# A change to a kernel

A Trainium2 kernel in Tile for eight cores. Each change is traced through the code before it is run; then its result is given, and at the end why.

## The inputs

From the reference program:

~~~python
kernel_name = 'mk_xattn_seq_d2_seqx_r8_a01c1d'
~~~

The reference program's inputs, by name, type and shape, before any split over the cores:

~~~text
x: bfloat16 [2, 512, 128]
ctx_768: bfloat16 [2, 154, 96]
L0_xattn_Wq: bfloat16 [128, 128]
L0_xattn_bq: bfloat16 [128]
L0_xattn_Wk: bfloat16 [96, 128]
L0_xattn_bk: bfloat16 [128]
L0_xattn_Wv: bfloat16 [96, 128]
L0_xattn_bv: bfloat16 [128]
L0_xattn_Wo: bfloat16 [128, 128]
L0_xattn_bo: bfloat16 [128]
L0_xattn_ln_g: bfloat16 [128]
L0_xattn_ln_b: bfloat16 [128]
L0_xattn_W1: bfloat16 [128, 512]
L0_xattn_b1: bfloat16 [512]
L0_xattn_W2: bfloat16 [512, 128]
L0_xattn_b2: bfloat16 [128]
L1_xattn_Wq1: bfloat16 [128, 1024]
L1_xattn_Wk1: bfloat16 [128, 1024]
L1_xattn_Wv1: bfloat16 [128, 1024]
L1_xattn_Wo1: bfloat16 [1024, 128]
L1_xattn_bo1: bfloat16 [128]
L1_xattn_Wq2: bfloat16 [128, 1024]
L1_xattn_Wk2: bfloat16 [96, 1024]
L1_xattn_Wv2: bfloat16 [96, 1024]
L1_xattn_Wo2: bfloat16 [1024, 128]
L1_xattn_bo2: bfloat16 [128]
L1_xattn_Wp: bfloat16 [128, 1024]
L1_xattn_bp: bfloat16 [1024]
L1_xattn_Wf: bfloat16 [512, 128]
L1_xattn_bf: bfloat16 [128]
L1_xattn_g1: bfloat16 [128]
L1_xattn_b1: bfloat16 [128]
L1_xattn_g2: bfloat16 [128]
L1_xattn_b2: bfloat16 [128]
L1_xattn_g3: bfloat16 [128]
L1_xattn_b3: bfloat16 [128]
~~~

## The kernel

This version passes the check below. Parts that the changes do not touch are left out, as marked.

~~~python
import numpy as np
import ml_dtypes
from concourse import mybir
import concourse.bass as bass
AF = mybir.ActivationFunctionType
OP = mybir.AluOpType
BF = mybir.dt.bfloat16
F32 = mybir.dt.float32
P = 128
SAFE_LO, SAFE_HI = 1e-30, 1e30
EXPSET = "natural_log_exp_and_others"
GELUSET = "gelu_and_others"
def input_shard_spec():
    return {
        "x": ("core_a", ("core_b", "hbm"), None),
        "ctx_768": ("core_a", None, None),
        "L1_xattn_Wq1": (None, ("core_a", "core_b", "hbm")),
        "L1_xattn_Wk1": (None, ("core_a", "core_b", "hbm")),
        "L1_xattn_Wq2": (None, ("core_b", "hbm")),
        "L1_xattn_Wk2": (None, ("core_b", "hbm")),
        "L1_xattn_Wv2": (None, ("core_b", "hbm")),
    }
def _consts():
    p = np.arange(P)
    bd = (p[:, None] // 32 == p[None, :] // 32).astype(np.float32)
    h = np.arange(16)
    live = (p[:, None] % 32 < 26)
    m0 = ((p[:, None] // 32 == h[None, :] // 4) & live).astype(np.float32)
    m2 = ((p[:, None] // 32 == h[None, :] % 4) & live).astype(np.float32)
    mj = ((p[:, None] // 8) % 4 == np.arange(4)[None, :]).astype(np.float32)
    hm = (p[:, None] // 8 == h[None, :]).astype(np.float32)
    return np.concatenate([bd, m0, m2, mj, hm], axis=1).astype(ml_dtypes.bfloat16)
def _ind4():
    ind4 = np.zeros((4, 4, P))
    for c in range(4):
        ind4[c, c] = 1
    return ind4.reshape(4, 512).astype(ml_dtypes.bfloat16)
def kernel(tc, ins, outs):
# ... lines 39 to 44 left out
    slot0 = nc.tensor.snap((ppid // 4) * 4)
    slotv = nc.vector.snap((nc.vector.partition_id() // 4) * 4)
    slotp = nc.gpsimd.snap((nc.gpsimd.partition_id() // 4) * 4)
    ctab = nc.inline_tensor(_consts(), name="ctab")
    itab = nc.inline_tensor(_ind4(), name="itab")
    with (
# ... lines 51 to 56 left out
        tc.psum_pool(name="po", bufs=2) as po,
        tc.psum_pool(name="pss", bufs=2) as pss,
    ):
        def after(inst, first):
            tc.add_manual_dep(inst.ins, first.ins.name,
                              mybir.DependencyInfo(mybir.DependencyClass.NoSync, mybir.DependencyReason.DATA),
                              reason="order")
        def wt(name, shape, src, eng):
            t = wp.tile(shape, BF, name=name)
            last[0] = eng.dma_start(out=t[:], in_=src)
            return t
        last = [None]
        def row(src, n=1):
            return src[:].rearrange("(a f) -> a f", a=n)
        zero = wp.tile([P, 8], BF, name="zero")
        seen = wp.tile([P, 2, 8], BF, name="seen")
        nc.vector.memset(zero[:], 0.0)
        zf = wp.tile([P, P], BF, name="zf")
        nc.vector.memset(zf[:], 0.0)
        def fill(t, n, prev):
            for _ in range(n):
                if t.dtype == BF:
                    m = nc.tensor.transpose(t, zf[:], zf[:])
                else:
                    m = nc.tensor.matmul(t, lhsT=zf[:], rhs=zf[:], start=True, stop=True)
                if prev is not None:
                    after(m, prev)
            return m
        seent = pm.tile([P, P], F32, tag="m", name="seenp")
        seenp = seent[0:1, 0:1]
        sni = nc.tensor.matmul(seenp, lhsT=zero[:, 0:1], rhs=zero[:, bass.ds(slot0, 1)], start=True, stop=True)
        ident_t = wp.tile([P, P], BF, name="ident")
        nc.vector.memset(ident_t[:], 0.0)
        idi = nc.gpsimd.affine_select(out=ident_t[:], in_=ident_t[:], compare_op=OP.not_equal, fill=1.0, base=0,
                                      pattern=[[-1, P]], channel_multiplier=1)
        ident = ident_t[:]
# ... lines 93 to 95 left out
        vc = wp.tile([P, len(vlist)], BF, name="vc")
        rows = wp.tile([1, 5, P], BF, name="rows")
        rlist = [("bo", L0), ("b2", L0), ("bo1", L1), ("bo2", L1), ("bf", L1)]
        roff = {n: i for i, (n, f) in enumerate(rlist)}
        def vload(n, f, eng):
            i = col[(n, f is L0)]
            last[0] = eng.dma_start(out=vc[:, i:i + 1], in_=f(n)[:].rearrange("(p a) -> p a", a=1))
        def rload(n, f, eng):
            last[0] = eng.dma_start(out=rows[:, roff[n], :], in_=row(f(n)))
        sp, act, gp = nc.sync, nc.scalar, nc.gpsimd
        cx = wt("cx", [77, 2, 96], ins["ctx_768"][0].rearrange("(p two) f -> p two f", two=2), sp)
        x0 = wt("x0", [P, P], ins["x"][0], act)
# ... lines 108 to 110 left out
        vload("bq", L0, act)
        tables = {"last": nc.scalar.preload_act_table_set(EXPSET)}
        after(tables["last"], last[0])
        vload("bv", L0, gp)
        after(last[0], idi)
        wv0 = wt("wv0", [96, P], L0("Wv")[:, :], sp)
        wk2 = wt("wk2", [96, 256], L1("Wk2")[:, :], sp)
        wv2 = wt("wv2", [96, 256], L1("Wv2")[:, :], sp)
        rload("bo", L0, gp)
        wo0 = wt("wo0", [P, P], L0("Wo")[:, :], gp)
        vload("ln_g", L0, gp)
        vload("ln_b", L0, gp)
        b1r = wt("b1r", [4, P], row(L0("b1"), 4), gp)
        ind4 = wt("ind4", [4, 512], itab[:, :], gp)
        rload("b2", L0, gp)
        vload("g1", L1, gp)
        vload("b1", L1, gp)
        gpl = last[0]
        wq2 = wt("wq2", [P, 256], L1("Wq2")[:, :], sp)
        wq1 = wt("wq1", [P, P], L1("Wq1")[:, :], sp)
# ... lines 131 to 133 left out
        wv1 = wt("wv1", [P, 1024], L1("Wv1")[:, :], sp)
        wo1 = wt("wo1", [P, 8, P], L1("Wo1").rearrange("(c p) f -> p c f", p=P), sp)
        rload("bo1", L1, sp)
        vload("g2", L1, sp)
# ... lines 138 to 151 left out
        ones = wp.tile([1, P], BF, name="ones")
        onesc = wp.tile([P, 1], BF, name="onesc")
        nc.vector.memset(onesc[:], 1.0)
        nc.vector.memset(ones[:], 1.0)
        eps = wp.tile([P, 1], F32, name="eps")
        nc.vector.memset(eps[:], 1e-5)
        v0m = ap.tile([P, 16, 9], BF, name="v0m")
        v0l = ap.tile([P, 16, 9], BF, name="v0l")
        vo = ap.tile([P, 16, 65], BF, name="vo")
        ctxT = ap.tile([96, 160], BF, name="ctxT")
        KM, KL, VM, VL, XW = 0, 512, 640, 900, 965
        xco = ap.tile([P, XW], BF, name="xco")
# ... lines 164 to 170 left out
        def misc(shape, dt=F32, nm="m"):
            return pm.tile(shape, dt, tag="m", name=nm)
        def rowbias(ps, n, start, stop):
            nc.tensor.matmul(ps, lhsT=ones[:, 0:ps.shape[0]], rhs=rows[:, roff[n], :], start=start, stop=stop)
        def c_(n, l0=False):
            i = col[(n, l0)]
            return vc[:, i:i + 1]
        nc.vector.tensor_copy(seen[:, 0, 0:1], zero[:, bass.ds(slotv, 1)])
        after(nc.gpsimd.tensor_copy(seen[:, 1, 0:1], zero[:, bass.ds(slotp, 1)]), gpl)
        fill(seent[:], 9, sni)
        tcx = misc([96, 2, 80], BF, nm="tcx")
        for i in range(2):
            tci = nc.tensor.transpose(tcx[:, i, 0:77], cx[:, i, :], ident[0:77, 0:77])
        nc.vector.tensor_copy(ctxT[:, 0:154].rearrange("p (a b) -> p a b", a=2), tcx[:, :, 0:77])
        tx = misc([P, P], BF, nm="tx")
        fill(tx[:], 2, tci)
        txi = nc.tensor.transpose(tx[:], x0[:], ident)
        xT = ap.tile([P, P], BF, name="xT")
        xti = nc.vector.tensor_copy(xT[:], tx[:])
        ctxl4 = ap.tile([96, 4, 32], BF, name="ctxl4")
        ctxL = ctxl4[:].rearrange("p a b -> p (a b)")
        kpl = po.tile([P, P], F32, tag="o", name="kpl")
        kpm = po.tile([P, P], F32, tag="o", name="kpm")
# ... lines 194 to 197 left out
        qps = [pss.tile([P, P], F32, tag="s", name="qps") for _ in range(2)]
# ... lines 199 to 201 left out
        k0m = ap.tile([P, P], BF, name="k0m")
        k0l = ap.tile([P, P], BF, name="k0l")
        bqm = ap.tile([P, 1], F32, name="bqm")
        mjf = ap.tile([P, 1], F32, name="mjf")
# ... lines 206 to 210 left out
        after(bqi, mji)
        nc.scalar.copy(k0m[:], kpm[:])
        qb = [ap.tile([P, 3, P], BF, name="qb0"), ap.tile([P, 1, P], BF, name="qb1")]
        qbi = nc.vector.scalar_tensor_tensor(qb[0][:], in0=qps[0][:].unsqueeze(1).broadcast_to([P, 3, P]), scalar=c_("bq", True),
# ... lines 215 to 217 left out
        el = ap.tile([P, 512], BF, name="el")
        e0 = ap.tile([P, 4, 512], BF, name="e0")
        sl = po.tile([P, 4, P], F32, tag="o", name="sl")
# ... lines 221 to 225 left out
        for gq in range(2):
            s = pss.tile([P, 2, 4, P], F32, tag="s", name="s")
            for b in range(2):
                for u in range(2):
                    g = gq * 2 + u
                    s0i = nc.tensor.matmul(s[:, u, part[b], :], lhsT=k0m[32 * g:32 * g + 32, :], rhs=qb[b][32 * g:32 * g + 32, :, :],
                                     start=True, stop=True, tile_position=(32 * g, 0))
            tables["last"] = nc.scalar.activation(e0[:, 2 * gq:2 * gq + 2, :].rearrange("p u f -> p (u f)"),
                                                  s[:].rearrange("p u b f -> p (u b f)"), AF.Exp, scale=sc0)
        for t, v in ((ctxl4[:], ctxT[:, 128:160].unsqueeze(1).broadcast_to([96, 4, 32])), (v0l[:, :, 8:9], m0.unsqueeze(2))):
            after(nc.vector.tensor_copy(t, v), qbi)
        vps = misc([P, 2, P], nm="vps")
        nc.tensor.matmul(vps[:, 0, :], lhsT=ctxT[:, 0:128], rhs=wv0[:], start=True, stop=True)
        nc.tensor.matmul(vps[:, 1, :], lhsT=ctxL, rhs=wv0[:], start=True, stop=True)
# ... lines 240 to 242 left out
        k2 = ap.tile([P, 2, 160], BF, name="k2")
        t = misc([P, 2, 160], nm="k2ps")
        for i in range(2):
            after(nc.tensor.matmul(t[:, i, :], lhsT=wk2[:, i * P:(i + 1) * P], rhs=ctxT[:], start=True, stop=True), s0i)
# ... lines 247 to 254 left out
        wT = ap.tile([P, 4, P], BF, name="wT")
        def wturn(a, ws, pe=None, dve=None):
            t = misc([P, 2, P], BF, nm="wTp")
            for i, w in enumerate(ws):
                tr = nc.tensor.transpose(t[:, i, :], w, ident)
                if pe is not None:
                    after(tr, pe)
            ev = nc.vector.tensor_copy(wT[:, a:a + 2, :], t[:])
            if dve is not None:
                after(ev, dve)
        wturn(2, (wq2[:, 0:P], wq2[:, P:2 * P]))
        identf = wp.tile([P, P], F32, name="identf")
        after(nc.vector.tensor_copy(identf[:], ident), qbi)
        o0 = po.tile([P, 16, 9], F32, tag="o", name="o0")
        first = None
        for j in range(4):
            mm = nc.tensor.matmul(o0[:, j::4, :], lhsT=el[:, j * P:(j + 1) * P], rhs=v0l[:, j::4, :],
                                  start=(j == 0), stop=False, skip_group_check=True)
            if j == 0:
                first = mm
            else:
                after(mm, first)
        for h in range(16):
            g, j = h // 4, h % 4
            o0i = nc.tensor.matmul(o0[:, h, :], lhsT=e0[:, g, j * P:(j + 1) * P], rhs=v0m[:, h, :],
                             start=False, stop=(h == 15), skip_group_check=True)
        rall = ap.tile([P, 48, 1], F32, name="rall")
        r0 = rall[:, 0:16]
        nc.vector.reciprocal(r0, o0[:, :, 8:9])
        a0 = ap.tile([P, P], BF, name="a0")
        nc.vector.tensor_tensor(a0[:].rearrange("p (h d) -> p h d", h=16), o0[:, :, 0:8],
                                r0.broadcast_to([P, 16, 8]), op=OP.mult)
        ta = misc([P, P], BF, nm="ta")
        fill(ta[:], 8, o0i)
        tai = nc.tensor.transpose(ta[:], a0[:], ident)
        aT = ap.tile([P, P], BF, name="aT")
        ati = nc.vector.tensor_scalar(aT[:], ta[:], scalar1=c_("bv", True), scalar2=None, op0=OP.add)
        ops = po.tile([P, P], F32, tag="o", name="ops")
        rowbias(ops[:], "bo", True, False)
        opi = nc.tensor.matmul(ops[:], lhsT=aT[:], rhs=wo0[:], start=False, stop=True)
        wturn(0, (wq1[:], wk1[:]), tai, ati)
        hti, mvi, hni, tpi = [None], [None], [None], [None]
        def layernorm_T(src, gname, bname, l0, tag, then_gelu, keep=None, mid=None, tp=None):
            st = dp.tile([P, 6], F32, name="st", tag="st")
            mv = dp.tile([P, 2], F32, name="mv", tag="mv")
            nc.vector.bn_stats(st[:], src)
            mvi[0] = nc.vector.bn_aggr(mv[:], st[:])
            lv = dp.tile([P, 1], F32, name="lv", tag="lv")
            rs = dp.tile([P, 1], F32, name="rs", tag="rs")
            ln = nc.scalar.activation(lv[:], mv[:, 1:2], AF.Ln, bias=eps[:])
            ex = nc.scalar.activation(rs[:], lv[:], AF.Exp, scale=-0.5)
            if tables:
                after(ln, tables["last"])
                tables["last"] = ex
                if then_gelu:
                    tables["last"] = nc.scalar.preload_act_table_set(GELUSET)
                    after(tables["last"], ex)
            if keep is not None:
                after(nc.vector.tensor_copy(keep, src), mvi[0])
# ... lines 314 to 316 left out
            hn = dp.tile([P, P], BF, name="hn", tag="hn")
            hni[0] = nc.vector.tensor_scalar(hn[:], src, scalar1=mv[:, 0:1], scalar2=rs[:], op0=OP.subtract, op1=OP.mult)
            if tp is None:
                tp = misc([P, P], BF, nm="tp")
            tpi[0] = nc.tensor.transpose(tp[:], hn[:], ident)
            hT = ap.tile([P, P], BF, name="hT" + tag)
            hti[0] = nc.vector.tensor_scalar(hT[:], tp[:], scalar1=c_(gname, l0), scalar2=c_(bname, l0),
                                             op0=OP.mult, op1=OP.add)
            return hT
        hpst = [pss.tile([P, 2, P], F32, tag="s", name="hps") for _ in range(2)]
        fps = po.tile([P, P], F32, tag="o", name="fps")
        xo = ap.tile([P, P], F32, name="xo")
        fpi = [None]
        def residual0():
            after(nc.vector.tensor_tensor(xo[:], ops[:], x0[:], op=OP.add), mvi[0])
            rowbias(fps[:], "b2", True, False)
            fpi[0] = nc.tensor.matmul(fps[:], lhsT=identf[:], rhs=xo[:], start=False, stop=False)
        mps = []
        for u in range(2):
            t = misc([P, P], nm="mps")
            mpi = nc.tensor.matmul(t[:], lhsT=wT[64 * u:64 * u + 64, 0, :], rhs=wT[64 * u:64 * u + 64, 1, :],
                                   start=True, stop=True, tile_position=(64 * u, 0))
# ... lines 339 to 342 left out
        mo = ap.tile([P, 2 * P], BF, name="mo")
        for u in range(2):
            after(nc.vector.tensor_copy(mo[:, u * P:(u + 1) * P], mps[u][:]), mvi[0])
        mall = ap.tile([P, 8, 2 * P], BF, name="mall")
# ... lines 347 to 350 left out
        hg = ap.tile([P, 4, P], BF, name="hg")
        for H in range(2):
            hps = hpst[H]
            fill(hps[:, 0, :], 6 - 3 * H, fpi[0] if H else tpi[0])
            nc.tensor.matmul(hps[:], lhsT=b1r[:], rhs=ind4[:, 256 * H:256 * H + 256], start=True, stop=False)
            for c in range(2):
                k = 2 * H + c
                hmm = nc.tensor.matmul(hps[:, c, :], lhsT=w1[:, k * P:(k + 1) * P], rhs=hT[:], start=False, stop=(c == 1))
            gl = nc.scalar.activation(hg[:, 2 * H:2 * H + 2, :], hps[:], AF.Gelu)
            after(gl, tables["last"])
            tables["last"] = gl
        tables["last"] = nc.scalar.preload_act_table_set(EXPSET)
        after(tables["last"], gl)
        tp1 = misc([P, P], BF, nm="tp")
        fill(tp1[:], 5, hmm)
        for c in range(4):
            f4 = nc.tensor.matmul(fps[:], lhsT=hg[:, c, :], rhs=w2[:, c, :], start=False, stop=(c == 3))
        x1 = ap.tile([P, P], F32, name="x1")
        fill(tp1[:], 18, f4)
        xnT = layernorm_T(fps[:], "g1", "b1", False, "1", False, x1[:], None, tp1)
        gT = ap.tile([P, 16, P], BF, name="gT")
        gmm = [None]
        def gproj(g):
            t = pm.tile([P, 4, P], F32, tag="m", name="gps") if g % 2 == 0 else po.tile([P, 4, P], F32, tag="o", name="gps")
            if g == 0:
                fill(t[:, 0, :], 5, tpi[0])
            for i in range(4):
                h = 4 * g + i
                gmm[0] = nc.tensor.matmul(t[:, i, :], lhsT=mall[:, h // 2, (h % 2) * P:(h % 2 + 1) * P], rhs=xnT[:],
                                          start=True, stop=True)
                if g > 1:
                    after(gmm[0], smm[0])
            if g != 1:
                nc.vector.tensor_copy(gT[:, 4 * g:4 * g + 4, :], t[:])
            else:
                nc.scalar.copy(gT[:, 4 * g:4 * g + 4, :], t[:])
        gproj(0)
        gproj(1)
        for b in range(2):
            t = pm.tile([P, 8, 64], F32, tag="m", name="vp") if b == 0 else po.tile([P, 8, 64], F32, tag="o", name="vp")
            vpi = nc.tensor.matmul(t[:], lhsT=xnT[:], rhs=wv1[:, 512 * b:512 * b + 512], start=True, stop=True)
            after(vpi, gmm[0])
            if b == 0:
                nc.vector.tensor_copy(vo[:, 0:8, 0:64], t[:])
            else:
                nc.scalar.copy(vo[:, 8:16, 0:64], t[:])
        xall = ap.tile([P, 8, P], BF, name="xall")
        va = [ap.tile([P, 8, 260], BF, name="va%d" % g) for g in range(4)]
        xca = ap.tile([P, 8, XW], BF, name="xca")
        own = [vo[:, 4 * g:4 * g + 4, :].rearrange("p a d -> p (a d)") for g in range(4)]
        xg = ap.tile([P, 8, P], BF, name="xg")
        cg = ap.tile([96, 8, 160], BF, name="cg")
        moves = [(xall, xnT[:])] + list(zip(va, own)) + [(xca, xco[:]), (xg, x0[:]), (cg, ctxT[:])]
        cct = tc.collective(replica_groups=groups, shared_outs=[m[0][:] for m in moves], sems=len(moves))
        cc = cct.__enter__()
        def send(k):
            cc.remote_dma_broadcast_einops(moves[k][0][:], moves[k][1], remote_sem=cc.sems[k], repeat="R p f -> S p R f")
        def recv_(k):
            cc.wait_inc(cc.sems[k], 16, acquire=[moves[k][0][:]])
        send(0)
        recv_(0)
        for k in range(1, 5):
            send(k)
        def xslot(c):
            return xall[:, bass.ds(slot0 + c, 1), :].rearrange("p a f -> p (a f)")
        on = ap.tile([P, 16, 64], BF, name="on")
        oT = ap.tile([P, 8, P], BF, name="oT")
        def vslot(c, g, i):
            return vx[g][:, c, 65 * i:65 * i + 65]
        pe_last = [None]
        def chain(inst):
            if pe_last[0] is not None:
                after(inst, pe_last[0])
            pe_last[0] = inst
        def norm(ops_, g, base, on):
            r = rall[:, base + 4 * g:base + 4 * g + 4]
            nc.vector.reciprocal(r, ops_[:, :, 64:65])
            nc.vector.tensor_tensor(on[:, 4 * g:4 * g + 4, :], ops_[:, :, 0:64], r.broadcast_to([P, 4, 64]), op=OP.mult)
        def turn(g, on, oT, ev, tag="m"):
            t = {"m": pm, "s": pss, "o": po}[tag].tile([P, 2, P], BF, tag=tag, name="oTp")
            for i in range(2):
                chain(nc.tensor.transpose(t[:, i, :], on[:, 4 * g + 2 * i:4 * g + 2 * i + 2, :].rearrange("p a d -> p (a d)"), ident))
            ev(oT[:, 2 * g:2 * g + 2, :], t[:])
        def proj(g, oT, wo, y):
            for i in range(2):
                k = 2 * g + i
                chain(nc.tensor.matmul(y, lhsT=oT[:, k, :], rhs=wo[:, k, :], start=False, stop=(k == 7)))
        smm = [None]
        def scores(g, cp):
            s = pss.tile([P, 2, 512], F32, tag="s", name="s")
            if smm[0] is None:
                fill(s[:, 0, 0:P], 5, vpi)
            for u in range(2):
                smm[0] = nc.tensor.matmul(s[:, u, :], lhsT=xslot(2 * cp + u),
                                 rhs=gT[:, 4 * g:4 * g + 4, :].rearrange("p a b -> p (a b)"), start=True, stop=True)
                if pe_last[0] is not None:
                    chain(smm[0])
            e = ep.tile([P, 2, 512], BF, tag="e", name="e")
            tables["last"] = nc.scalar.activation(e[:], s[:], AF.Exp, scale=0.125)
            return e
        units = [(g, cp) for g in range(4) for cp in range(2)]
# ... lines 452 to 456 left out
        for u in range(2):
            t = pm.tile([P, 2, 160], F32, tag="m", name="kk") if u else po.tile([P, 2, 160], F32, tag="o", name="kk")
            sl_ = slice(64 * u, 64 * u + 64)
            for i in range(2):
                mm = nc.tensor.matmul(t[:, i, :], lhsT=wT[sl_, 2 + i, :], rhs=k2[sl_, i, :], start=True, stop=True,
                                      tile_position=(64 * u, 0))
                after(mm, smm[0])
            for lo, hi, n in ((KM, KL, P), (KL, VM, 32)):
                off = 0 if n == P else P
                dst = xco[:, lo:hi].rearrange("p (i u s) -> p u i s", i=2, u=2)[:, u]
                nc.vector.tensor_copy(dst, t[:, :, off:off + n])
        recv_(1)
        recv_(2)
        send(5)
        recv_(3)
        recv_(4)
        recv_(5)
        send(6)
        send(7)
        recv_(6)
        recv_(7)
        cct.__exit__(None, None, None)
        vx = [ap.tile([P, 4, 260], BF, name="vx%d" % g) for g in range(4)]
        v2m = ap.tile([P, 4, 260], BF, name="v2m")
        v2l = ap.tile([P, 4, 260], BF, name="v2l")
        nc.gpsimd.tensor_copy(v2m[:], xca[:, bass.ds(slotp, 4), VM:VL])
        nc.gpsimd.tensor_tensor(v2l[:].rearrange("p c (j d) -> p c j d", d=65),
                                xca[:, bass.ds(slotp, 4), VL:XW].unsqueeze(2).broadcast_to([P, 4, 4, 65]),
                                m2[:, 0:4].unsqueeze(1).unsqueeze(3).broadcast_to([P, 4, 4, 65]), op=OP.mult)
        y1 = None
        ogs = {}
        def attend_unit(u):
            g, cp = units[u]
            if cp == 0:
                nc.vector.tensor_copy(vx[g][:], va[g][:, bass.ds(slotv, 4), :])
                ogs[g] = po.tile([P, 4, 65], F32, tag="o", name="og")
            og = ogs[g]
            for v in range(2):
                c = 2 * cp + v
                for i in range(4):
                    chain(nc.tensor.matmul(og[:, i, :], lhsT=es[u][:, v, i * P:(i + 1) * P], rhs=vslot(c, g, i),
                                           start=(c == 0 and i == 0), stop=(c == 3 and i == 3), skip_group_check=True))
            if cp == 1:
                norm(og, g, 16, on)
        es.append(scores(*units[4]))
        attend_unit(0)
        es.append(scores(*units[5]))
        attend_unit(1)
        es.append(scores(*units[6]))
        attend_unit(2)
        es.append(scores(*units[7]))
        attend_unit(3)
        y1 = misc([P, P], nm="y1")
        chain(nc.tensor.matmul(y1[:], lhsT=ones[:], rhs=rows[:, roff["bo1"], :], start=True, stop=False))
        chain(nc.tensor.matmul(y1[:], lhsT=identf[:], rhs=x1[:], start=False, stop=False))
        turn(0, on, oT, nc.vector.tensor_copy)
        attend_unit(4)
        turn(1, on, oT, nc.vector.tensor_copy)
        attend_unit(5)
        proj(0, oT, wo1, y1[:])
        attend_unit(6)
        attend_unit(7)
        proj(1, oT, wo1, y1[:])
        turn(2, on, oT, nc.scalar.copy)
        turn(3, on, oT, nc.vector.tensor_copy, "s")
        proj(2, oT, wo1, y1[:])
        proj(3, oT, wo1, y1[:])
        x2 = ap.tile([P, P], F32, name="x2")
        y2 = misc([P, P], nm="y2")
        sl2 = po.tile([P, 4, P], F32, tag="o", name="sl2")
        fill(sl2[:, 0, :], 10, pe_last[0])
        def residual2():
            chain(nc.tensor.matmul(y2[:], lhsT=ones[:], rhs=rows[:, roff["bo2"], :], start=True, stop=False))
            chain(nc.tensor.matmul(y2[:], lhsT=identf[:], rhs=x2[:], start=False, stop=False))
            fill(sl2[:, 0, :], 5, pe_last[0])
        x2T = layernorm_T(y1[:], "g2", "b2", False, "2", False, x2[:], residual2)
        on2 = ap.tile([P, 16, 64], BF, name="on2")
        oT2 = ap.tile([P, 8, P], BF, name="oT2")
        el2 = ap.tile([P, 4, P], BF, name="el2")
        def xcs(c, lo, n):
            return xca[:, bass.ds(slot0 + c, 1), lo:lo + n].rearrange("p a f -> p (a f)")
        e2 = []
        fill(sl2[:, 0, :], 5, tpi[0])
        for g in range(4):
            nc.tensor.matmul(sl2[:, g, :], lhsT=xcs(g, KL, P), rhs=x2T[:], start=True, stop=True)
        nc.scalar.activation(el2[:], sl2[:], AF.Exp, scale=0.125)
        for g in range(4):
            s = (pss, pss, po, pm)[g].tile([P, 4, P], F32, tag="ssom"[g], name="s2")
            for i in range(4):
                s2i = nc.tensor.matmul(s[:, i, :], lhsT=xcs(g, KM + i * P, P), rhs=x2T[:], start=True, stop=True)
            e = ep.tile([P, 4, P], BF, tag="e", name="e2")
            tables["last"] = nc.scalar.activation(e[:], s[:], AF.Exp, scale=0.125)
            e2.append(e)
        pe_last[0] = s2i
        def cross_unit(g):
            og = (pss, po)[g % 2].tile([P, 4, 65], F32, tag="so"[g % 2], name="og2")
            chain(nc.tensor.matmul(og[:], lhsT=el2[:, g, :], rhs=v2l[:, g, :].rearrange("p (h d) -> p h d", d=65),
                                   start=True, stop=False, skip_group_check=True))
            for i in range(4):
                chain(nc.tensor.matmul(og[:, i, :], lhsT=e2[g][:, i, :], rhs=v2m[:, g, 65 * i:65 * i + 65],
                                       start=False, stop=(i == 3), skip_group_check=True))
            norm(og, g, 32, on2)
        cross_unit(0)
        cross_unit(1)
        cross_unit(2)
        cross_unit(3)
        turn(0, on2, oT2, nc.scalar.copy)
        turn(1, on2, oT2, nc.scalar.copy, "s")
        proj(0, oT2, wo2, y2[:])
        proj(1, oT2, wo2, y2[:])
        turn(2, on2, oT2, nc.vector.tensor_copy, "o")
        turn(3, on2, oT2, nc.vector.tensor_copy)
        proj(2, oT2, wo2, y2[:])
        proj(3, oT2, wo2, y2[:])
        x3 = ap.tile([P, P], F32, name="x3")
        hst = [(pss if n < 2 else po).tile([P, 2, P], F32, tag="s" if n < 2 else "o", name="hgt") for n in range(4)]
        fill(hst[0][:, 0, :], 16, pe_last[0])
        x3T = layernorm_T(y2[:], "g3", "b3", False, "3", True, x3[:])
        ok = ap.tile([P, 48], F32, name="ok")
        ok2 = ap.tile([P, 48], F32, name="ok2")
        okp = ap.tile([P, 1], F32, name="okp")
        okall = ap.tile([P, 8], F32, name="okall")
        rf = rall[:].rearrange("p a b -> p (a b)")
        nc.gpsimd.tensor_scalar(ok[:], rf, scalar1=SAFE_LO, scalar2=None, op0=OP.is_ge)
        nc.gpsimd.tensor_scalar(ok2[:], rf, scalar1=SAFE_HI, scalar2=None, op0=OP.is_le)
        nc.gpsimd.tensor_tensor(ok2[:], ok2[:], ok[:], op=OP.mult)
        okr = nc.vector.tensor_reduce(okp[:], ok2[:], axis=mybir.AxisListType.X, op=OP.min)
        after(okr, mvi[0])
        with tc.collective(replica_groups=groups, shared_outs=[okall[:]], sems=1) as cc:
            (recv,) = cc.sems
            cc.remote_dma_broadcast_einops(okall[:].unsqueeze(2), okp[:], remote_sem=recv, repeat="R p f -> S p R f")
            cc.wait_inc(recv, 16, acquire=[okall[:]])
        hs = []
        for base in (4, 0):
            for H in range(2):
                t = hst[len(hs)]
                if len(hs) == 1:
                    fill(t[:, 0, :], 5, tpi[0])
                bm = nc.tensor.matmul(t[:], lhsT=bpr[:, base // 4, :], rhs=ind4[:, 256 * H:256 * H + 256], start=True, stop=False)
                after(bm, pe_last[0])
                hs.append(t)
        gg = ap.tile([P, 4, P], BF, name="gg")
        ag = ap.tile([P, 4, P], BF, name="ag")
        y3 = [misc([64, P], nm="y3"), misc([64, P], nm="y3")]
        x3h = ap.tile([P, 2, P], BF, name="x3h")
        after(nc.vector.tensor_copy(x3h[:, 0, :], x3[:]), hti[0])
        nc.vector.tensor_tensor(x3h[:, 1, :], x3[:], x3h[:, 0, :], op=OP.subtract)
        for n, base in ((0, 4), (2, 0), (1, 4), (3, 0)):
            for c in range(2):
                k = base + 2 * (n % 2) + c
                hmm = nc.tensor.matmul(hs[n][:, c, :], lhsT=wpp[:, k * P:(k + 1) * P], rhs=x3T[:], start=False, stop=(c == 1))
        for e in range(2):
            bm = nc.tensor.matmul(y3[e][:], lhsT=ones[:, 0:64], rhs=rows[:, roff["bf"], :], start=True, stop=False)
            if e:
                after(bm, hmm)
        for i in range(2):
            for e in range(2):
                rm = nc.tensor.matmul(y3[e][:], lhsT=ident_t[:, e::2], rhs=x3h[:, i, :], start=False, stop=False)
                after(rm, hmm)
        okb = ap.tile([P, 8], BF, name="okb")
        nc.gpsimd.tensor_copy(okb[:], okall[:])
        okps = pss.tile([1, 8], F32, tag="s", name="okps")
        okm_ = nc.tensor.matmul(okps[:], lhsT=onesc[:], rhs=okb[:], start=True, stop=True)
        after(okm_, rm)
        for H in range(2):
            h2 = slice(2 * H, 2 * H + 2)
            gl = nc.scalar.activation(gg[:, h2, :], hs[H][:], AF.Gelu)
            after(gl, tables["last"])
            agi = nc.vector.tensor_tensor(ag[:, h2, :], hs[2 + H][:], gg[:, h2, :], op=OP.mult)
            for e in range(2):
                for c in (2 * H, 2 * H + 1):
                    ymm = nc.tensor.matmul(y3[e][:], lhsT=ag[:, c, e::2], rhs=wf[:, c, :], start=False, stop=(c == 3))
                    after(ymm, okm_ if H else rm)
        oki = ap.tile([1, 8], mybir.dt.int32, name="oki")
        okm = ap.tile([1, 1], mybir.dt.int32, name="okm")
        after(nc.vector.tensor_copy(oki[:], okps[:]), agi)
        nc.vector.tensor_reduce(okm[:], oki[:], axis=mybir.AxisListType.X, op=OP.min)
        okv = nc.values_load(okm[0:1, 0:1], min_val=0, max_val=128)
        xf = ap.tile([64, 2 * P], BF, name="xf")
        xfi = nc.vector.tensor_copy(xf[:, 0:P], y3[0][:])
        nc.scalar.copy(xf[:, P:2 * P], y3[1][:])
        every = ap.tile([64, 8, 2 * P], BF, name="every")
        with tc.collective(replica_groups=groups, shared_outs=[every[:]], sems=1) as cc:
            (recv,) = cc.sems
            cc.remote_dma_broadcast_einops(every[:], xf[:], remote_sem=recv, repeat="R p f -> S p R f")
            cc.wait_inc(recv, 16, acquire=[every[:]])
        nc.sync.dma_start(out=out.rearrange("b (r q e) f -> q (b r) (e f)", q=64, e=2), in_=every[:])
        def fallback():
            ds = bass.ds
            X = mybir.AxisListType.X
            def ft(shape, name, dt=BF):
                return fp.tile(shape, dt, tag=name, name=name)
            def transposed(src, name, rows_=P, cols=P):
                t = misc([cols, rows_], BF, nm="ftp")
                nc.tensor.transpose(t[:], src, ident)
                o = ft([cols, rows_], name)
                nc.vector.tensor_copy(o[:], t[:])
                return o
            def mm_sb(lhsT, rhs, m, n, name):
                t = misc([m, n], nm="fmm")
                nc.tensor.matmul(t[:], lhsT=lhsT, rhs=rhs, start=True, stop=True)
                o = ft([m, n], name)
                nc.vector.tensor_copy(o[:], t[:])
                return o
            def attend(qT, kT, scale, dst, vals, d):
                n = kT.shape[-1]
                s = misc([P, n], nm="fs")
                nc.tensor.matmul(s[:], lhsT=qT, rhs=kT, start=True, stop=True)
                mx = ft([P, 1], "fmx", F32)
                nm = ft([P, 1], "fnm", F32)
                sm = ft([P, 1], "fsm", F32)
                rc = ft([P, 1], "frc", F32)
                nc.vector.tensor_reduce(mx[:], s[:], axis=X, op=OP.max)
                nc.vector.tensor_scalar(nm[:], mx[:], scalar1=-scale, scalar2=None, op0=OP.mult)
                p = ft([P, n], "fp%d" % n)
                nc.scalar.activation(p[:], s[:], AF.Exp, bias=nm[:], scale=scale, accum_out=sm[:])
                nc.vector.reciprocal(rc[:], sm[:])
                parts = [transposed(p[:, a:min(a + P, n)], "fpT%d" % (a + n), cols=min(P, n - a)) for a in range(0, n, P)]
                o = po.tile([P, d], F32, tag="o", name="fo")
                for i, (pt, v) in enumerate(zip(parts, vals)):
                    nc.tensor.matmul(o[:], lhsT=pt[:], rhs=v, start=(i == 0), stop=(i == len(vals) - 1))
                nc.vector.tensor_scalar(dst, o[:], scalar1=rc[:], scalar2=None, op0=OP.mult)
            def out_proj(onat, w, bias, res, name):
                y = po.tile([P, P], F32, tag="o", name="fy")
                rowbias(y[:], bias, True, False)
                for k in range(8):
                    oT_ = transposed(onat[:, k * P:(k + 1) * P], "foT")
                    nc.tensor.matmul(y[:], lhsT=oT_[:], rhs=w[:, k, :], start=False, stop=(k == 7))
                o = ft([P, P], name, F32)
                nc.vector.tensor_tensor(o[:], y[:], res, op=OP.add)
                return o
            tables.clear()
            x1g = ap.tile([P, 8, P], F32, name="x1g")
            xng = ap.tile([P, 8, P], BF, name="xng")
            fout = ap.tile([P, 8, P], BF, name="fout")
            with tc.For_i(0, 8, 1) as i:
                xs = ft([P, P], "fxs")
                nc.vector.tensor_copy(xs[:], xg[:, ds(i, 1), :].rearrange("p a f -> p (a f)"))
                cT = ft([96, 160], "fcT")
                nc.vector.tensor_copy(cT[:], cg[:, ds(i, 1), :].rearrange("p a f -> p (a f)"))
                xT_ = transposed(xs[:], "fxT")
                t = misc([P, P], nm="fq")
                nc.tensor.matmul(t[:], lhsT=wq0[:], rhs=xT_[:], start=True, stop=True)
                qT = ft([P, P], "fqT")
# ... lines 701 to 705 left out
                with tc.For_i(0, 16, 1) as h:
                    qm = ft([P, P], "fqm")
                    nc.vector.tensor_tensor(qm[:], qT[:], hm[:, ds(h, 1)].broadcast_to([P, P]), op=OP.mult)
                    oh = ft([P, 8], "foh")
                    vh = ft([P, 8], "fvh")
                    vl = ft([26, 8], "fvl")
                    nc.vector.tensor_copy(vh[:], vM[:, ds(h * 8, 8)])
                    nc.vector.tensor_copy(vl[:], vL[:, ds(h * 8, 8)])
                    attend(qm[:], kT[:], float(8 ** -0.5), oh[:], [vh[:], vl[:]], 8)
                    nc.vector.tensor_copy(an[:, ds(h * 8, 8)], oh[:])
                t = misc([P, P], BF, nm="fta")
                nc.tensor.transpose(t[:], an[:], ident)
                aT_ = ft([P, P], "faT")
                nc.vector.tensor_scalar(aT_[:], t[:], scalar1=c_("bv", True), scalar2=None, op0=OP.add)
                ops_ = po.tile([P, P], F32, tag="o", name="fops")
# ... lines 721 to 725 left out
                hp = pss.tile([P, 4, P], F32, tag="s", name="fhp")
# ... lines 727 to 731 left out
                f_ = po.tile([P, P], F32, tag="o", name="ff")
# ... lines 733 to 737 left out
                nc.vector.tensor_tensor(xr[:], f_[:], l0o[:], op=OP.add)
                nc.vector.tensor_copy(x1g[:, ds(i, 1), :].rearrange("p a f -> p (a f)"), xr[:])
                xn_ = layernorm_T(xr[:], "g1", "b1", False, "f", False)
                nc.vector.tensor_copy(xng[:, ds(i, 1), :].rearrange("p a f -> p (a f)"), xn_[:])
            with tc.For_i(0, 8, 4) as b0:
                xb = ft([P, 4, P], "fxb")
                nc.vector.tensor_copy(xb[:], xng[:, ds(b0, 4), :])
                with tc.For_i(0, 4, 1) as j:
                    xi = ft([P, P], "fxi", F32)
                    nc.vector.tensor_copy(xi[:], x1g[:, ds(b0 + j, 1), :].rearrange("p a f -> p (a f)"))
                    xq = ft([P, P], "fxq")
                    nc.vector.tensor_copy(xq[:], xb[:, ds(j, 1), :].rearrange("p a f -> p (a f)"))
                    onat = ft([P, 1024], "fon")
                    xbf = xb[:].rearrange("p a f -> p (a f)")
                    with tc.For_i(0, 16, 1) as h:
                        whs = ft([P, 64], "fwh")
                        mh = ft([P, P], "fmh")
                        nc.vector.tensor_copy(whs[:], wv1[:, ds(h * 64, 64)])
                        nc.vector.tensor_copy(mh[:], mall[:].rearrange("p r f -> p (r f)")[:, ds(h * P, P)])
                        qT = mm_sb(mh[:], xq[:], P, P, "fqh")
                        vs = [mm_sb(xb[:, c, :], whs[:], P, 64, "fvh%d" % c) for c in range(4)]
                        oh = ft([P, 64], "foh2")
                        attend(qT[:], xbf, 0.125, oh[:], [v[:] for v in vs], 64)
                        nc.vector.tensor_copy(onat[:, ds(h * 64, 64)], oh[:])
                    xb2 = out_proj(onat, wo1, "bo1", xi[:], "fx2")
                    xq = layernorm_T(xb2[:], "g2", "b2", False, "f", False)
# ... lines 764 to 780 left out
                    for base in (4, 0):
                        t = pss.tile([P, 4, P], F32, tag="s", name="fhp")
# ... lines 783 to 791 left out
                    y = po.tile([P, P], F32, tag="o", name="fy3")
# ... lines 793 to 802 left out
~~~

## The check

Each version is built for the chip and then run in the instruction-level simulator with its race detector on. The run must end, and the outputs must be finite and agree with the reference within bounds. A version can fail by a data race, a semaphore race, a deadlock, NaN or inf, wrong values, a read of memory that it has not written, or a refusal by the build. The simulator fills memory that was never written with NaN and refuses most reads of bytes that still belong to an earlier tile. Tile gives a tile its slot at its first write; tiles of one tag take their slots in the order in which the code first writes them, while other ready work may be reordered; a deadlock over slots is found when the kernel is built.

## Change 1, to the kernel above

~~~diff
--- before.py
+++ after.py
@@ -117,6 +117,7 @@
         wk2 = wt("wk2", [96, 256], L1("Wk2")[:, :], sp)
         wv2 = wt("wv2", [96, 256], L1("Wv2")[:, :], sp)
         rload("bo", L0, gp)
+        after(last[0], idi)
         wo0 = wt("wo0", [P, P], L0("Wo")[:, :], gp)
         vload("ln_g", L0, gp)
         vload("ln_b", L0, gp)
@@ -381,7 +382,9 @@
                 if g > 1:
                     after(gmm[0], smm[0])
             if g != 1:
-                nc.vector.tensor_copy(gT[:, 4 * g:4 * g + 4, :], t[:])
+                gci = nc.vector.tensor_copy(gT[:, 4 * g:4 * g + 4, :], t[:])
+                if g == 3:
+                    after(gci, vxi[0])
             else:
                 nc.scalar.copy(gT[:, 4 * g:4 * g + 4, :], t[:])
         gproj(0)
@@ -401,6 +404,10 @@
         xg = ap.tile([P, 8, P], BF, name="xg")
         cg = ap.tile([96, 8, 160], BF, name="cg")
         moves = [(xall, xnT[:])] + list(zip(va, own)) + [(xca, xco[:]), (xg, x0[:]), (cg, ctxT[:])]
+        vx = [ap.tile([P, 4, 260], BF, name="vx%d" % g) for g in range(4)]
+        vxi = [None]
+        def take(g):
+            vxi[0] = nc.vector.tensor_copy(vx[g][:], va[g][:, bass.ds(slotv, 4), :])
         cct = tc.collective(replica_groups=groups, shared_outs=[m[0][:] for m in moves], sems=len(moves))
         cc = cct.__enter__()
         def send(k):
@@ -411,6 +418,8 @@
         recv_(0)
         for k in range(1, 5):
             send(k)
+        recv_(1)
+        take(0)
         def xslot(c):
             return xall[:, bass.ds(slot0 + c, 1), :].rearrange("p a f -> p (a f)")
         on = ap.tile([P, 16, 64], BF, name="on")
@@ -465,9 +474,8 @@
                 off = 0 if n == P else P
                 dst = xco[:, lo:hi].rearrange("p (i u s) -> p u i s", i=2, u=2)[:, u]
                 nc.vector.tensor_copy(dst, t[:, :, off:off + n])
-        recv_(1)
+        send(5)
         recv_(2)
-        send(5)
         recv_(3)
         recv_(4)
         recv_(5)
@@ -476,7 +484,6 @@
         recv_(6)
         recv_(7)
         cct.__exit__(None, None, None)
-        vx = [ap.tile([P, 4, 260], BF, name="vx%d" % g) for g in range(4)]
         v2m = ap.tile([P, 4, 260], BF, name="v2m")
         v2l = ap.tile([P, 4, 260], BF, name="v2l")
         nc.gpsimd.tensor_copy(v2m[:], xca[:, bass.ds(slotp, 4), VM:VL])
@@ -488,7 +495,8 @@
         def attend_unit(u):
             g, cp = units[u]
             if cp == 0:
-                nc.vector.tensor_copy(vx[g][:], va[g][:, bass.ds(slotv, 4), :])
+                if g:
+                    take(g)
                 ogs[g] = po.tile([P, 4, 65], F32, tag="o", name="og")
             og = ogs[g]
             for v in range(2):
@@ -506,20 +514,20 @@
         attend_unit(2)
         es.append(scores(*units[7]))
         attend_unit(3)
+        turn(0, on, oT, nc.vector.tensor_copy)
+        attend_unit(4)
+        attend_unit(5)
         y1 = misc([P, P], nm="y1")
         chain(nc.tensor.matmul(y1[:], lhsT=ones[:], rhs=rows[:, roff["bo1"], :], start=True, stop=False))
         chain(nc.tensor.matmul(y1[:], lhsT=identf[:], rhs=x1[:], start=False, stop=False))
-        turn(0, on, oT, nc.vector.tensor_copy)
-        attend_unit(4)
-        turn(1, on, oT, nc.vector.tensor_copy)
-        attend_unit(5)
         proj(0, oT, wo1, y1[:])
         attend_unit(6)
+        turn(1, on, oT, nc.vector.tensor_copy)
+        proj(1, oT, wo1, y1[:])
         attend_unit(7)
-        proj(1, oT, wo1, y1[:])
         turn(2, on, oT, nc.scalar.copy)
+        proj(2, oT, wo1, y1[:])
         turn(3, on, oT, nc.vector.tensor_copy, "s")
-        proj(2, oT, wo1, y1[:])
         proj(3, oT, wo1, y1[:])
         x2 = ap.tile([P, P], F32, name="x2")
         y2 = misc([P, P], nm="y2")
@@ -540,14 +548,17 @@
         for g in range(4):
             nc.tensor.matmul(sl2[:, g, :], lhsT=xcs(g, KL, P), rhs=x2T[:], start=True, stop=True)
         nc.scalar.activation(el2[:], sl2[:], AF.Exp, scale=0.125)
-        for g in range(4):
+        def cross_scores(g):
             s = (pss, pss, po, pm)[g].tile([P, 4, P], F32, tag="ssom"[g], name="s2")
             for i in range(4):
-                s2i = nc.tensor.matmul(s[:, i, :], lhsT=xcs(g, KM + i * P, P), rhs=x2T[:], start=True, stop=True)
+                mm = nc.tensor.matmul(s[:, i, :], lhsT=xcs(g, KM + i * P, P), rhs=x2T[:], start=True, stop=True)
+                if g:
+                    chain(mm)
+                else:
+                    pe_last[0] = mm
             e = ep.tile([P, 4, P], BF, tag="e", name="e2")
             tables["last"] = nc.scalar.activation(e[:], s[:], AF.Exp, scale=0.125)
             e2.append(e)
-        pe_last[0] = s2i
         def cross_unit(g):
             og = (pss, po)[g % 2].tile([P, 4, 65], F32, tag="so"[g % 2], name="og2")
             chain(nc.tensor.matmul(og[:], lhsT=el2[:, g, :], rhs=v2l[:, g, :].rearrange("p (h d) -> p h d", d=65),
@@ -556,15 +567,15 @@
                 chain(nc.tensor.matmul(og[:, i, :], lhsT=e2[g][:, i, :], rhs=v2m[:, g, 65 * i:65 * i + 65],
                                        start=False, stop=(i == 3), skip_group_check=True))
             norm(og, g, 32, on2)
-        cross_unit(0)
-        cross_unit(1)
-        cross_unit(2)
-        cross_unit(3)
+        for g in range(4):
+            cross_scores(g)
+        for g in range(4):
+            cross_unit(g)
         turn(0, on2, oT2, nc.scalar.copy)
         turn(1, on2, oT2, nc.scalar.copy, "s")
         proj(0, oT2, wo2, y2[:])
+        turn(2, on2, oT2, nc.scalar.copy, "o")
         proj(1, oT2, wo2, y2[:])
-        turn(2, on2, oT2, nc.vector.tensor_copy, "o")
         turn(3, on2, oT2, nc.vector.tensor_copy)
         proj(2, oT2, wo2, y2[:])
         proj(3, oT2, wo2, y2[:])
@@ -600,11 +611,17 @@
         y3 = [misc([64, P], nm="y3"), misc([64, P], nm="y3")]
         x3h = ap.tile([P, 2, P], BF, name="x3h")
         after(nc.vector.tensor_copy(x3h[:, 0, :], x3[:]), hti[0])
-        nc.vector.tensor_tensor(x3h[:, 1, :], x3[:], x3h[:, 0, :], op=OP.subtract)
+        x3i = nc.vector.tensor_tensor(x3h[:, 1, :], x3[:], x3h[:, 0, :], op=OP.subtract)
+        okb = ap.tile([P, 8], BF, name="okb")
+        nc.gpsimd.tensor_copy(okb[:], okall[:])
+        okps = pss.tile([1, 8], F32, tag="s", name="okps")
+        okm_ = nc.tensor.matmul(okps[:], lhsT=onesc[:], rhs=okb[:], start=True, stop=True)
+        after(okm_, tpi[0])
         for n, base in ((0, 4), (2, 0), (1, 4), (3, 0)):
             for c in range(2):
                 k = base + 2 * (n % 2) + c
                 hmm = nc.tensor.matmul(hs[n][:, c, :], lhsT=wpp[:, k * P:(k + 1) * P], rhs=x3T[:], start=False, stop=(c == 1))
+                after(hmm, okm_)
         for e in range(2):
             bm = nc.tensor.matmul(y3[e][:], lhsT=ones[:, 0:64], rhs=rows[:, roff["bf"], :], start=True, stop=False)
             if e:
@@ -613,11 +630,11 @@
             for e in range(2):
                 rm = nc.tensor.matmul(y3[e][:], lhsT=ident_t[:, e::2], rhs=x3h[:, i, :], start=False, stop=False)
                 after(rm, hmm)
-        okb = ap.tile([P, 8], BF, name="okb")
-        nc.gpsimd.tensor_copy(okb[:], okall[:])
-        okps = pss.tile([1, 8], F32, tag="s", name="okps")
-        okm_ = nc.tensor.matmul(okps[:], lhsT=onesc[:], rhs=okb[:], start=True, stop=True)
-        after(okm_, rm)
+        oki = ap.tile([1, 8], mybir.dt.int32, name="oki")
+        okm = ap.tile([1, 1], mybir.dt.int32, name="okm")
+        after(nc.vector.tensor_copy(oki[:], okps[:]), x3i)
+        nc.vector.tensor_reduce(okm[:], oki[:], axis=mybir.AxisListType.X, op=OP.min)
+        okv = nc.values_load(okm[0:1, 0:1], min_val=0, max_val=128)
         for H in range(2):
             h2 = slice(2 * H, 2 * H + 2)
             gl = nc.scalar.activation(gg[:, h2, :], hs[H][:], AF.Gelu)
@@ -626,12 +643,7 @@
             for e in range(2):
                 for c in (2 * H, 2 * H + 1):
                     ymm = nc.tensor.matmul(y3[e][:], lhsT=ag[:, c, e::2], rhs=wf[:, c, :], start=False, stop=(c == 3))
-                    after(ymm, okm_ if H else rm)
-        oki = ap.tile([1, 8], mybir.dt.int32, name="oki")
-        okm = ap.tile([1, 1], mybir.dt.int32, name="okm")
-        after(nc.vector.tensor_copy(oki[:], okps[:]), agi)
-        nc.vector.tensor_reduce(okm[:], oki[:], axis=mybir.AxisListType.X, op=OP.min)
-        okv = nc.values_load(okm[0:1, 0:1], min_val=0, max_val=128)
+                    after(ymm, rm)
         xf = ap.tile([64, 2 * P], BF, name="xf")
         xfi = nc.vector.tensor_copy(xf[:, 0:P], y3[0][:])
         nc.scalar.copy(xf[:, P:2 * P], y3[1][:])
~~~

### Trace

1. The diff in order.
- Hunk 1: an order edge from `rload("bo")` on the gpsimd queue to `idi`.
- Hunk 2: the `gT` copy for g == 3 is ordered after `vxi[0]`.
- Hunk 3: the `vx` tiles are created earlier, and `take(g)` copies `va[g]` to `vx[g]` on VectorE.
- Hunk 4: `recv_(1)` and `take(0)` now follow the first sends.
- Hunk 5: `send(5)` goes before `recv_(2)`; the old `recv_(1)` place is emptied.
- Hunks 6 and 7: the late `vx` creation goes; `attend_unit` calls `take(g)` for g > 0.
- Hunk 8: `y1`, the turns and the projections are reordered (pools pm, po, pss).
- Hunks 9 and 10: `cross_scores` chains its matmuls; the cross units follow in a loop; `turn(2)` of layer 2 moves ahead of `proj(1)` and uses ScalarE.
- Hunks 11 to 13: `okb`, `okps`, `okm_`, `oki`, `okm` and `okv` move ahead of the feed-forward matmuls; `after(hmm, okm_)` is added; `okps` is still `pss`, tag "s".

2. Hunk 1. `after(last[0], idi)` orders one gpsimd DMA behind the `affine_select` on the same engine. `idi` needs only `ident_t` after its memset, so no path leads back. It closes.

3. Hunks 3, 4, 6 and 7: who writes `va[0]` before `take(0)` reads it? `recv_(1)` is `wait_inc(cc.sems[1], 16, acquire=[va[0]])`, written directly before `take(0)`. `moves[1]` is `va[0]`, and `send(1)` ran in `range(1, 5)`. Its source `own[0]` is `vo[:, 0:4, :]`, filled by the `vp` copy for b = 0, which stands before the sends. For g = 1, 2, 3, `take(g)` runs in `attend_unit(2)`, `(4)` and `(6)`, after `recv_(2)` to `recv_(4)`. `slotv` with 4 rows covers 0..3 or 4..7 of 8. `vx[g]` is `[P, 4, 260]`, as is the slice. Each read has its writer.

4. Can the early `recv_(1)` leave cores waiting on each other? Every core issues `send(0)`, `recv_(0)`, `send(1..4)` and only then `recv_(1)`. What `recv_(1)` awaits is issued by each peer before that peer's own `recv_(1)`. `send(5)` reads `xco`, whose printed writers are the VectorE copies from `kk`; those stand before it in the code. No cross-core loop appears.

5. Hunk 2: does `after(gci, vxi[0])` loop? When `gproj(3)` is traced, `vxi[0]` is `take(0)` if the call is among the lines left out after `units`, since `take(0)` precedes them. `take(0)` needs `va[0]` only, and that does not need `gT` group 3. The call itself is unseen, but on this reading it closes.

6. Hunk 8: pm slots. PSUM has 8 banks, as the Trainium skill's PSUM page states. `pss` holds `[P, 2, 512]` fp32, 4096 bytes, so two banks per buffer and four for bufs=2; po with bufs=2 takes two more, leaving at most two for pm. Written order: `turn(0)` takes one pm slot and releases it with its VectorE copy; `y1` takes one and stays; `turn(1)` and `turn(2)` use the other in turn; `turn(3)` uses "s". `proj(0)` still follows the two `y1` opening matmuls, and `proj(3)` is last with `stop=(k == 7)`. Accumulation order is k = 0..7, and `start=True` comes first. `turn(1)` reads `on` group 1, normalised in `attend_unit(3)`, earlier. No loop arises.

7. Hunk 9: the cross scores. Tags are s, s, o, m for g = 0..3, as before, and `pe_last[0] = mm` is set on the first group, after which later ones chain. Written order remains all scores, then all units, so slot order does not change. `e2[g]` exists before `cross_unit(g)` reads it. Moving `turn(2)` before `proj(1)` needs `norm` of group 2, which was issued in `cross_unit(2)`; its po slot follows the release of `og2` group 1, whose norm does not depend on `turn(2)`. It closes.

8. Hunks 11 to 13: which pss slots are held when `okps` is first written? `hst = [(pss if n < 2 else po).tile(... "s" if n < 2 else "o" ...)]`. `hst[0]` gets its slot at `fill(hst[0][:, 0, :], 16, ...)`; `hst[1]` gets its slot at the fill under `len(hs) == 1`. Both are written in the code before `okps`, and pss has `bufs=2`. Earlier "s" tiles cannot leave a spare: two buffers, two live tiles. So `okps` as the third "s" tile needs a slot of `hst[0]` or `hst[1]`.

9. When is such a slot released? A tile is released only after all its accessors. For `hst[0]` these include the `hmm` matmuls for (n, base) = (0, 4), and `nc.scalar.activation(gg[:, h2, :], hs[0][:], AF.Gelu)` for H = 0. For `hst[1]` they are the `hmm` matmuls for (1, 4) and the Gelu for H = 1. The loop issues (0,4), (2,0), (1,4), (3,0), two matmuls each, eight in all.

10. Is there an edge from `okm_` to those matmuls? The added line inside the inner loop is `after(hmm, okm_)`, and it covers all eight, the first with n = 0, c = 0, k = 4 included. Hence the circle: `okm_` waits for a pss slot; the slot waits for the Gelu on `hs[0]` (or `hs[1]`); the Gelu reads what the `hmm` matmuls write into that tile; those matmuls are ordered after `okm_`. Either slot gives the same circle.

11. Does the old arrangement break this circle? There, `after(okm_, rm)` put `okm_` behind the `hmm` matmuls, and the slot could come free after the H = 0 Gelu; only the H = 1 output matmuls stood behind `okm_`. That Gelu did not need `okm_`. The new edge reverses the dependence. Could `okps` be placed before the `hst` tiles? Tiles of one tag are first written in code order, and the fill and bias matmuls on `hst[0]` and `hst[1]` come first, so no reordering helps.

12. Remaining places. `oki` after `x3i` and the int32 reduce wait on `okps`, so they sit behind the same block. `ymm` after `rm` alone orders PE work behind the y3 seeds and is harmless. `okb` on gpsimd reads SBUF `okall`, acquired by the collective, and is legal. The omitted part of `layernorm_T` does not bear on the slots named above.

13. Weighing. The slot circle of steps 8 to 10 is certain on every schedule and is found while slots are allotted during the build, ahead of any simulated value. No other hunk shows a fault in its printed lines. The forecast is a deadlock over the "s" slots of pss, reported at build time.

Verdict before the run: it deadlocks (chance of passing: 3 in 100).

### Result

The version deadlocked.

~~~text
concourse.bass_interp.DeadlockException: Deadlock detected!
Tile okps_894 (needed by I-895, InstMatmult from kernel.py::618) is waiting for a slot of tag 's' of pool 'pss' (bufs=2); all of that tag's slots are held by hgt_828, hgt_829.
If the tiles on a line above must be live at the same time, raise bufs= for their tag or give some of them another tag.
Core 0, ins I-896, InstMatmult from kernel.py::623 deadlocked waiting for instruction I-895, InstMatmult from kernel.py::618 to start in instruction I-896
Core 0, ins I-897, InstMatmult from kernel.py::623 deadlocked waiting for instruction I-895, InstMatmult from kernel.py::618 to start in instruction I-897
Core 0, ins I-897, InstMatmult from kernel.py::623 deadlocked waiting for instruction I-896, InstMatmult from kernel.py::623 to start in instruction I-897
Core 0, ins I-899, InstMatmult from kernel.py::623 deadlocked waiting for instruction I-898, InstMatmult from kernel.py::623 to start in instruction I-899
Core 0, ins I-902, InstMatmult from kernel.py::623 deadlocked waiting for instruction I-895, InstMatmult from kernels/tile_own_6
~~~

## Trying a fix

Steps 8 to 10 found this: `okps_894`, needed by I-895, wants an "s" slot of `pss` (bufs=2), both held by `hgt_828` and `hgt_829`, while I-896, an `hmm` matmul, waits for I-895. `okps` needs a slot outside that circle; tag "m" frees one before `hmm`. The message is cut.

~~~diff
--- before.py
+++ after.py
@@ -615,5 +615,5 @@
         okb = ap.tile([P, 8], BF, name="okb")
         nc.gpsimd.tensor_copy(okb[:], okall[:])
-        okps = pss.tile([1, 8], F32, tag="s", name="okps")
+        okps = misc([1, 8], nm="okps")
         okm_ = nc.tensor.matmul(okps[:], lhsT=onesc[:], rhs=okb[:], start=True, stop=True)
         after(okm_, tpi[0])
~~~

In tag "m", `okps` follows `y2` and the layer norm's `tp`, whose readers do not need `okm_`. The two `y3` tiles are written later and take the slots that `hti[0]` and the `oki` copy release; neither waits for `hmm` or `y3`. No new bank is needed. The remaining risk is a fault in the earlier reordering or the early `values_load` that the stopped build concealed; it looks small. Chance of passing: 87 in 100.

The patched version passed the check.

The pass confirms that tag "m" has a slot for `okps`; the patched version was not run on a chip. The patch cures the circle and keeps `after(hmm, okm_)`. A `y3` tile may now have to wait for the `oki` copy. Tag "o" of `po` would not serve, because `hst[2]` and `hst[3]` are live there. The count of `pm` slots was a guess at left-out lines. No run tested the other hunks alone.

## Why change 1 failed

The rule that decides the case is the check's own: a tile gets its slot at its first write, and tiles of one tag are first written in code order. A slot is free only once the accessors of its earlier tile are done.

Before the change `okps` was also the third "s" tile, but `after(okm_, rm)` put `okm_` behind the `hmm` matmuls, so the H = 0 Gelu could free `hst[0]`.

On a chip. The build stops while the instructions are being ordered, so no program exists and nothing reaches a chip.

The trace in hindsight. The forecast of a deadlock was right, and steps 8 to 10 decided it. Step 11 overstates one point: "only the H = 1 output matmuls stood behind `okm_`". The `oki` copy reads `okps`, so that copy, the `okm` reduce and `okv` also stood behind it. The circle is unaffected. Step 1 is wrong in part: `oki`, `okm` and `okv` move ahead of the Gelu loop, but they still stand after the `hmm` matmuls and the `y3` seeds in the code. Step 3 says that the `vp` copy fills `own[0]`; it writes columns 0 to 63 of each head, and the writer of column 64 is not in the printed lines.

Step 5 rested on left-out lines for the call of `gproj(3)`. Step 6 bounded `pm` at two buffers, its count being left out. The patched version leaves the moved receives, `take(g)`, the reordered turns and the chained cross scores as they were, so its pass settles for the check that together they do no harm.

To carry over. When an edge makes work on live tiles wait for an instruction that first writes another tile of the same pool and tag, count the buffers and check whether releasing one needs the very work now held back.
